# A change to a kernel

A Trainium2 kernel in raw Bass. Each change is traced through the code before it is run; then its result is given, and at the end why.

## The inputs

From the reference program:

~~~python
kernel_name = 'mk_adaln_d2_jaxref_r8_ca90e5'
~~~

The reference program's inputs, by name, type and shape:

~~~text
L0_attn_hidden_states: float32 [8, 256, 128]
L0_attn_Wq: float32 [128, 128]
L0_attn_bq: float32 [128]
L0_attn_Wv: float32 [128, 128]
L0_attn_bv: float32 [128]
L0_attn_anomaly_matrix: float32 [128, 128]
L0_ffn_router_w: float32 [128, 8]
L0_ffn_router_b: float32 [8]
L0_ffn_sw1: float32 [128, 256]
L0_ffn_sb1: float32 [256]
L0_ffn_sw2: float32 [256, 128]
L0_ffn_sb2: float32 [128]
L0_ffn_rw1: float32 [8, 128, 256]
L0_ffn_rb1: float32 [8, 256]
L0_ffn_rw2: float32 [8, 256, 128]
L0_ffn_rb2: float32 [8, 128]
L0_c: float32 [8, 128]
L0_wmod: float32 [128, 768]
L1_attn_Wq: float32 [128, 128]
L1_attn_bq: float32 [128]
L1_attn_Wk: float32 [128, 128]
L1_attn_bk: float32 [128]
L1_attn_Wv: float32 [128, 128]
L1_attn_bv: float32 [128]
L1_attn_temperature: float32 [16, 1, 1]
L1_ffn_gate_w: float32 [8, 128]
L1_ffn_w_gate: float32 [8, 128, 176]
L1_ffn_w_up: float32 [8, 128, 176]
L1_ffn_w_down: float32 [8, 176, 128]
L1_ffn_sw_gate: float32 [128, 176]
L1_ffn_sw_up: float32 [128, 176]
L1_ffn_sw_down: float32 [176, 128]
L1_ffn_shared_gate_w: float32 [1, 128]
L1_c: float32 [8, 128]
L1_wmod: float32 [128, 768]
~~~

## The kernel

This version passes the check below. Parts that the changes do not touch are left out, as marked.

~~~python
from contextlib import ExitStack
import concourse.bass as bass
from concourse import mybir
D = 128
B, S = 8, 256
TOK = B * S
NT = TOK // D
TPB = S // D
NP = B // 2
TPP = NT // NP
PT = TOK // NP
E = 8
H0 = 256
C0 = H0 // D
# ... lines 15 to 29 left out
def two_block_adaln(nc, a, out, scratch):
    fp32, fp32r = mybir.dt.float32, mybir.dt.float32r
    bf16, u32 = mybir.dt.bfloat16, mybir.dt.uint32
    ACT, ALU, AX = mybir.ActivationFunctionType, mybir.AluOpType, mybir.AxisListType
    with ExitStack() as ctx:
        def sb(name, shape, dt=fp32):
            return ctx.enter_context(nc.sbuf_tensor(name, shape, dt))
        def sem(name):
            return ctx.enter_context(nc.semaphore(name))
        X = sb("X", [128, NT, D])
# ... lines 40 to 45 left out
        with ExitStack() as early:
# ... lines 47 to 49 left out
            PRT = sb_early("PRT", [128, B, TPB, S])
            tqT = sb_early("tqT", [128, TOK])
            V = sb_early("V", [128, NT, D])
            w0q = sb_early("w0q", [128, D]); w0v = sb_early("w0v", [128, D]); w0a = sb_early("w0a", [128, D])
            b0v = sb_early("b0v", [128, D])
            mrow0 = sb_early("mrow0", [128, B, D])
# ... lines 56 to 59 left out
        ident = sb("ident", [128, 128])
        ones = sb("ones", [128, 128])
        iota = sb("iota", [128, E])
# ... lines 63 to 70 left out
        hidh = sb("hidh", [128, 3, PT], fp32r)
        hidl = sb("hidl", [128, 3, PT], fp32r)
        O = sb("O", [128, 2, GPB, S])
        def ex1(g, j):
            return EX[:, g % 4, j, :] if g % 4 < 3 else EX3[:, j, :]
        stage1 = tmp[:, :, :].rearrange("p r n -> p (r n)")[:, 0:FP]
# ... lines 77 to 83 stand in the diff
        rw1 = sb("rw1", [128, E + 1])
        WH = sb("WH", [128, 3 * FP], fp32r)
        WL = sb("WL", [128, 3 * FP], fp32r)
        wmod = sb("wmod", [128, 2, 6 * D])
        act_out = wmod[:, :, :].rearrange("p l n -> p (l n)").rearrange("p (r n) -> p r n", r=3)
        cT = sb("cT", [128, 2, B]); scT = sb("scT", [128, 2, B])
        G = sb("G", [128, GR, PT])
        mrow1 = sb("mrow1", [128, B, D])
        mcol = sb("mcol", [128, 2, 6, B])
        gtmc = sb("gtmc", [128, 2, B])
        st = sb("st", [128, NT, 6]); mv = sb("mv", [128, 4, NT, 2])
        ve = sb("ve", [128, 4, NT]); rstd = sb("rstd", [128, 4, NT])
# ... lines 96 to 102 stand in the diff
        lg = sb("lg", [128, RP, E + 1]); ld = sb("ld", [128, RP, E + 1]); ex = sb("ex", [128, RP, E + 1])
        nmr = sb("nmr", [128, RP]); top = sb("top", [128, RP, 8]); tix = sb("tix", [128, RP, 8], u32)
# ... lines 105 to 111 stand in the diff
        nm1 = sb("nm1", [128, 4, HPG, 2]); Z1 = sb("Z1", [128, 4, HPG, 2])
# ... lines 113 to 120 stand in the diff
                 "s0_ps", "nm0_ready", "p0_ready", "pt_ps", "pt_sb", "c0_ps", "c0_read", "x0_ready",
                 "w0_high", "w0_low", "zeroed", "stage_loaded", "w1_high", "w1_low",
# ... lines 123 to 127 left out
                 "o1_ready", "gated", "x1_ready", "v_step", "pool_const"]
        for k in range(4):
            names += [f"ve_ready{k}", f"rstd_ready{k}", f"xn_ready{k}", f"xt_ps{k}", f"xt_sb{k}"]
        s = {n: sem(n) for n in names}
        ld_x = [sem(f"ld_x{p}") for p in range(NP)]
        kv_out = [sem(f"kv_out{r}") for r in range(KVR)]
        kv_in = [sem(f"kv_in{p}") for p in range(NP)]
        ao_out = [sem(f"ao_out{b}") for b in range(B)]
# ... lines 136 to 141 stand in the diff
            return v.rearrange("(p n) -> p n", n=n)
        def tiles(p):
# ... lines 144 to 148 left out
        def cols(p):
            return slice(PT * p, PT * p + PT)
        def block0(i):
            return (i + E * C0) % STEPS0
# ... lines 153 to 157 left out
            return 1 if q < NP * E else len(experts_of(q - NP * E))
        def gates_loaded(q):
# ... lines 160 to 199 stand in the diff
            load(b1q[:, :], per_partition(a["L1_attn_bq"], 1), "ld_w1")
            load(b1k, a["L1_attn_bk"].partition_broadcast(128), "ld_w1")
            load(temp[:, :], a["tempT"], "ld_w1")
            load(rw1[:, 0:E], a["gate_wT"], "ld_r1")
            load(rw1[:, E:E + 1], a["shared_gateT"], "ld_r1")
            def load_experts_1(w):
                sp.wait_ge(s["zeroed"], w + 1)
                if w < 2:
                    routed, shared = (("L1_ffn_w_gate", "L1_ffn_sw_gate"), ("L1_ffn_w_up", "L1_ffn_sw_up"))[w]
                    sp.dma_start(stage1[:, 0:E * H1].rearrange("p (e i) -> p e i", e=E),
                                 a[routed].rearrange("e d i -> d e i")).then_inc(s["stage_loaded"], 16)
                    sp.dma_start(stage1[:, E * H1:F1], a[shared]).then_inc(s["stage_loaded"], 16)
                else:
# ... lines 213 to 217 left out
                    sp.dma_start(down[:, n, :], a["L1_ffn_sw_down"][0:D, :]).then_inc(s["stage_loaded"], 16)
                    sp.dma_start(down[0:H1 - D, n + 1, :], a["L1_ffn_sw_down"][D:H1, :]
                                 ).then_inc(s["stage_loaded"], 16)
            def gates_store(n):
                sp.wait_ge(s["wt_sb"], n + 1)
                sp.dma_start(scratch["gw"][n, 0:E + n // NP, :], WT[0:E + n // NP, n % 2, :]).then_inc(gw_out, 16)
            def gate_load(q):
# ... lines 225 to 228 left out
                if first:
                    sp.wait_ge(gw_out, 16 * (n + 1))
                if q >= GR:
                    sp.wait_ge(s["bc_read"], gates_used(q - GR))
# ... lines 233 to 242 left out
            def kv_store(p, part=None):
                for t in tiles(p) if part is None else tiles(p)[2 * part:2 * part + 2]:
                    sp.wait_ge(s["kvs_ready"], t + 1)
                    sp.dma_start(scratch["kv"][:, t * D:(t + 1) * D, :].rearrange("o p c -> p o c"),
                                 kvs[:, t % KVR, :, :].bitcast(fp32)).then_inc(kv_out[t % KVR], 16)
            def kv_load(p, heads=range(HPG)):
                for r in range(KVR):
                    sp.wait_ge(kv_out[r], 16 * TPP * (p + 1) // KVR)
                if p >= 2:
                    sp.wait_ge(s["s1_ps"], HPG * GPP * (p - 1))
# ... lines 253 to 259 left out
            def attention_out(b):
                sp.wait_ge(s["o1_ready"], GPB * (b + 1))
                for j in range(HPG):
                    dst = scratch["ao"][b * S:(b + 1) * S, :].rearrange(
                        "(g j d h) c -> j d g (h c)", j=HPG, d=DH, h=2)[j]
                    sp.dma_start(dst, O[32 * j:32 * j + DH, b % 2, :, :]).then_inc(ao_out[b], 16)
                sp.wait_ge(ao_out[b], 16 * HPG)
# ... lines 267 to 269 left out
            def store_rows(p):
                sp.wait_ge(s["z_read"], NP + p + 1)
                sp.dma_start(out.rearrange("(t p) d -> p t d", p=128)[:, TPP * p:TPP * p + TPP, :],
                             X[:, TPP * p:TPP * p + TPP, :]).then_inc(stored, 16)
# ... lines 274 to 317 left out
            sp.wait_ge(stored, 16 * NP)
        @block.gpsimd
        def _(pool):
# ... lines 321 to 327 stand in the diff
                nc.gpsimd.tensor_tensor(rstd[:, k, ts], ve[:, k, ts], mhalf[:, 0:TPP], ALU.pow
                                        ).then_inc(s[f"rstd_ready{k}"], 1)
            def norm(p):
                pool.wait_ge(s["ss_ready"], p + 1)
                ts = slice(TPP * p, TPP * p + TPP)
                nc.gpsimd.tensor_tensor(nrm[:, ts], ss[:, ts], phalf[:, 0:TPP], ALU.pow
                                        ).then_inc(s["nrm_ready"], 1)
            def add_attention0(b):
                pool.wait_ge(s["c0_read"], b + 1)
                ts = slice(TPB * b, TPB * b + TPB)
                nc.gpsimd.tensor_tensor(X[:, ts, :], X[:, ts, :], ctmp[:, b % 2, :, :], ALU.add
                                        ).then_inc(s["x0_ready"], 1)
            def low_weights(n):
                pool.wait_ge(s["w0_high"], n + 1)
                c = slice(4 * D * n, 4 * D * n + 4 * D)
                nc.gpsimd.tensor_tensor(WL[:, c], stage0[:, c], WH[:, c].bitcast(fp32), ALU.subtract
                                        ).then_inc(s["w0_low"], 1)
            def low_input(l, p):
                n = NP * l + p
                pool.wait_ge(s["xh_ready"], n + 1)
# ... lines 348 to 371 stand in the diff
                    pool.wait_ge(s["down_done"], u - 2)
                nc.gpsimd.tensor_tensor(hidl[:, u % 3, :], source, hidh[:, u % 3, :].bitcast(fp32), ALU.subtract
                                        ).then_inc(s["low_ready"], 1)
            for u in range(NP * STEPS0):
                p, i = divmod(u, STEPS0)
                low_part(u, act_out[:, u % 3, :] if i < C0 else hidf0[:, u % 4, :])
# ... lines 378 to 413 left out
            def attention_residual(b):
# ... lines 415 to 420 left out
                nc.gpsimd.tensor_tensor(X[:, ts, :], X[:, ts, :], AO[:, ts, :], ALU.add).then_inc(s["x1_ready"], 1)
# ... lines 422 to 451 left out
        def _(dve):
            v = nc.vector
            step = [0]
            def link(ins):
                step[0] += 1
                ins.then_inc(s["v_step"], 1)
                dve.wait_ge(s["v_step"], step[0])
            def guard(dst, gate, tmp):
                v.tensor_scalar(tmp, gate, 0.0, 2.0, ALU.is_ge, ALU.mult)
                link(v.scalar_tensor_tensor(out=gate, in0=gate, scalar=-1.0, in1=gate, op0=ALU.mult, op1=ALU.max))
                link(v.tensor_scalar(gate, gate, 0.25, None, ALU.max))
                return v.scalar_tensor_tensor(out=dst, in0=tmp, scalar=-1.0, in1=gate,
                                              op0=ALU.add, op1=ALU.mult)
            def pair(p):
                return slice(TPP * p, TPP * p + TPP)
            def ln_stats(k, p, half=None):
# ... lines 468 to 482 left out
            def ln_apply(k, p, half=None):
                dve.wait_ge(s[f"rstd_ready{k}"], p + 1)
                if k >= 1:
                    dve.wait_ge(s[f"xt_ps{k - 1}"], p + 1)
                for t in {None: tiles(p), 0: tiles(p)[0:2], 1: tiles(p)[2:4]}[half]:
                    last = v.tensor_scalar(SC[:, t, :], X[:, t, :], mv[:, k, t, 0:1],
                                           rstd[:, k, t:t + 1], ALU.subtract, ALU.mult)
                if half != 0:
                    last.then_inc(s[f"xn_ready{k}"], 1)
            def router_logits(l, p):
# ... lines 493 to 505 left out
            def router_weights(l, p, part):
# ... lines 507 to 555 left out
            def kv(*ts):
                for t in ts:
# ... lines 558 to 562 left out
                    v.tensor_tensor(kvf[:, t % 2, 0, :], ps[:, 0:D], b1v[:, :], ALU.add)
                    link(v.scalar_tensor_tensor(out=kvf[:, t % 2, 1, :], in0=ps[:, D:2 * D],
                                                scalar=temp[:, t % 2:t % 2 + 1], in1=b1kt[:, t % 2, :],
                                                op0=ALU.mult, op1=ALU.add))
                    link(v.tensor_copy(kvs[:, t % KVR, 0:4:2, :], kvf[:, t % 2, :, :]))
# ... lines 568 to 583 stand in the diff
            def norms(p):
                dve.wait_ge(s["nrm_ready"], p + 1)
                link(v.tensor_scalar(rn[:, pair(p)], nrm[:, pair(p)], 1e-9, None, ALU.add))
                link(v.reciprocal(rn[:, pair(p)], rn[:, pair(p)]))
                if p >= 2:
                    dve.wait_ge(s["rn_ps"], p - 1)
                v.tensor_tensor(dg[:, p % 2, :, :], ident[:, :].unsqueeze(1).broadcast_to([128, TPP, D]),
                                rn[:, pair(p)].unsqueeze(2).broadcast_to([128, TPP, D]), ALU.mult
                                ).then_inc(s["dg_ready"], 1)
            def unit_input(p):
                dve.wait_ge(s["rn_ps"], p + 1)
                v.tensor_tensor(XT[:, cols(p)], XT[:, cols(p)], P[:, bank_rn[p], :], ALU.mult
                                ).then_inc(s["xt_sb0"], 1)
            def values(p):
                dve.wait_ge(s["v0_ps"], p + 1)
                v.tensor_tensor(V[:, pair(p), :],
                                P[:, bank_v0[p], :].rearrange("p (t d) -> p t d", d=D),
                                b0v[:, :].unsqueeze(1).broadcast_to([128, TPP, D]), ALU.add).then_inc(s["v0_sb"], 1)
# ... lines 602 to 615 stand in the diff
                    t = TPB * b + i
                    last = v.scalar_tensor_tensor(out=ctmp[:, b % 2, i, :], in0=P[:, bank_c0(b), i * D:(i + 1) * D],
                                                  scalar=nz[:, t:t + 1], in1=mrow0[:, b, :],
                                                  op0=ALU.mult, op1=ALU.mult)
                last.then_inc(s["c0_read"], 1)
            def statistics0(p):
# ... lines 622 to 674 stand in the diff
                p, i = divmod(u, STEPS0)
                if i >= C0:
                    q = p * E + i // C0 - 1
# ... lines 678 to 681 left out
                    v.tensor_tensor(hidf0[:, u % 4, :], P[:, bank_up(u), :], G[:, q % GR, :],
                                    ALU.mult).then_inc(s["bc_read"], 1)
# ... lines 684 to 693 left out
                if p >= 1:
# ... lines 695 to 702 left out
                    if i == 17 and p == 1:
                        dve.wait_ge(s["ld_w1"], 16 * N_LD["ld_w1"])
# ... lines 705 to 711 left out
            def maxima(g, h):
                bank = bank_s1(g, 2 * h)
                dve.wait_ge(s["s1_ps"], HPG * g + 2 * h + 2)
                v.tensor_reduce(nm1[:, g % 4, 2 * h:2 * h + 2, :],
                                P[:, bank:bank + 2, :].rearrange("p j (h s) -> p (j h) s", h=2),
                                AX.X, ALU.max, negate=True).then_inc(s["nm1_ready"], 1)
# ... lines 718 to 767 left out
            for n in range(NP * C1):
# ... lines 769 to 778 left out
                v.tensor_tensor(hidf[:, n % 2, :], P[:, bank_u(n), :], G[:, q % GR, :],
                                ALU.mult).then_inc(s["bc_read"], 1)
# ... lines 781 to 787 left out
                if p in (0, 1) and i in (5, 7):
                    ln_stats(3, p + 2, i // 2 - 2)
# ... lines 790 to 796 left out
        @block.scalar
# ... lines 798 to 806 stand in the diff
                for h in range(2):
                    b = 2 * p + h
                    last = sc.activation(XT[:, b * S:(b + 1) * S], P[:, bank_xt0[p], h * S:(h + 1) * S],
                                         ACT.Identity, bias=mcol[:, 0, 0, b:b + 1], scale=mcol[:, 0, 1, b:b + 1])
                last.then_inc(s["hh_ready"], 1)
                act.wait_ge(s["hh_ready"], 2 * p + 1)
                sc.activation(HH[:, cols(p)], XT[:, cols(p)], ACT.Square).then_inc(s["hh_ready"], 1)
            def high_weights(n):
                c = slice(4 * D * n, 4 * D * n + 4 * D)
                sc.activation(WH[:, c], stage0[:, c], ACT.Copy).then_inc(s["w0_high"], 1)
            def queries0(p):
                act.wait_ge(s["q0_ps"], p + 1)
# ... lines 819 to 830 stand in the diff
                for h in range(2):
                    b = 2 * p + h
                    last = sc.activation(XT[:, b * S:(b + 1) * S], P[:, MISC, h * S:(h + 1) * S], ACT.Identity,
                                         bias=mcol[:, l, m, b:b + 1], scale=mcol[:, l, m + 1, b:b + 1])
                last.then_inc(s[f"xt_sb{k}"], 1)
            def high_input(l, p):
# ... lines 837 to 839 left out
                sc.activation(XH[:, p % 2, :], XT[:, cols(p)], ACT.Copy).then_inc(s["xh_ready"], 1)
            def router_exp(l, p):
                act.wait_ge(s["rd_ready"], NP * l + p + 1)
# ... lines 843 to 889 stand in the diff
                sc.activation(qT[:, cols(p)], P[:, MISC, :], ACT.Identity, bias=b1q[:, :]).then_inc(s["q1_sb"], 1)
            def high_part(u, source):
                if u >= 3:
                    act.wait_ge(s["down_done"], u - 2)
                sc.activation(hidh[:, u % 3, :], source, ACT.Copy).then_inc(s["high_ready"], 1)
            act.wait_ge(s["ld_b"], 16 * N_LD["ld_b"])
            act.wait_ge(s["ld_w1"], 16 * N_LD["ld_w1"])
            def high0(u):
                p, i = divmod(u, STEPS0)
                if i >= C0:
                    act.wait_ge(s["bc_read"], p * E * C0 + i - C0 + 1)
# ... lines 901 to 904 left out
            for u in range(NP * STEPS0):
# ... lines 906 to 908 left out
                if i < C0 and p >= 1:
                    act.wait_ge(s["low_ready"], (p - 1) * STEPS0 + C0)
                sc.activation(act_out[:, u % 3, :] if i < C0 else P[:, bank_up(u), :], P[:, bank_up(u), :], ACT.Gelu,
                              bias=ub0[:, e, c:c + 1]).then_inc(s["act_ready"], 1)
# ... lines 913 to 956 left out
            def high1(n):
                act.wait_ge(s["bc_read"], NP * E * C0 + n + 1)
                high_part(base + n, hidf[:, n % 2, :])
            for n in range(NP * C1):
# ... lines 961 to 966 left out
                sc.activation(act_out[:, n % 3, :], P[:, bank_g(n), :], ACT.Silu).then_inc(s["gact_ready"], 1)
# ... lines 968 to 982 left out
        def _(pe):
            mm = nc.tensor.matmul
            reader = {}
            def claim(bank, who, value):
                if bank in reader:
                    pe.wait_ge(*reader[bank])
                reader[bank] = (s[who], value)
            def split_mm(bank, w, m, xh, xl, start, stop):
# ... lines 991 to 1001 stand in the diff
                pe.wait_ge(s[f"xn_ready{k}"], p + 1)
                claim(bank, f"xt_sb{k}", p + 1)
                for i, t in enumerate(tiles(p)):
                    last = nc.tensor.transpose(P[:, bank, i * D:(i + 1) * D], SC[:, t, :], ident[:, :])
                last.then_inc(s[f"xt_ps{k}"], 1)
# ... lines 1007 to 1019 stand in the diff
                pe.wait_ge(s["hh_ready"], 2 * p + 2)
                claim(bank_ss[p], "ss_ready", p + 1)
                for i, t in enumerate(tiles(p)):
                    last = mm(P[:, bank_ss[p], i:i + 1], HH[:, t * D:(t + 1) * D], ones[:, 0:1], start=True, stop=True)
                last.then_inc(s["ss_ps"], 1)
            def norms(p):
                pe.wait_ge(s["dg_ready"], p + 1)
                claim(bank_rn[p], "xt_sb0", p + 1)
                mm(P[:, bank_rn[p], :], ones[:, :], dg[:, p % 2, :, :].rearrange("p t d -> p (t d)"),
                   start=True, stop=True).then_inc(s["rn_ps"], 1)
            def project_q0(p):
                pe.wait_ge(s["xt_sb0"], p + 1)
                claim(bank_q0[p], "q0_sb", p + 1)
                mm(P[:, bank_q0[p], :], w0q[:, :], XT[:, cols(p)], start=True, stop=True).then_inc(s["q0_ps"], 1)
            def project_v0(p):
                claim(bank_v0[p], "v0_sb", p + 1)
                for i, t in enumerate(tiles(p)):
                    last = mm(P[:, bank_v0[p], i * D:(i + 1) * D], XT[:, t * D:(t + 1) * D], w0v[:, :],
                              start=True, stop=True)
                last.then_inc(s["v0_ps"], 1)
            def anomaly_queries(p):
                pe.wait_ge(s["q0_sb"], p + 1)
                claim(bank_tq[p], "tq_sb", p + 1)
                mm(P[:, bank_tq[p], :], w0a[:, :], qT[:, cols(p)], start=True, stop=True).then_inc(s["tq_ps"], 1)
            def scores0(b):
                pe.wait_ge(s["tq_sb"], b // 2 + 1)
# ... lines 1046 to 1051 left out
            def transpose_numerators(b):
                pe.wait_ge(s["p0_ready"], TPB * (b + 1))
                claim(bank_pt(b), "pt_sb", b + 1)
                for j in range(TPB):
                    for i in range(TPB):
                        last = nc.tensor.transpose(P[:, bank_pt(b), j * S + i * D:j * S + (i + 1) * D],
                                                   PR[:, TPB * b + i, j * D:(j + 1) * D], ident[:, :])
                last.then_inc(s["pt_ps"], 1)
            def context0(b):
                pe.wait_ge(s["pt_sb"], b + 1)
                pe.wait_ge(s["v0_sb"], b // 2 + 1)
                claim(bank_c0(b), "c0_read", b + 1)
                for i in range(TPB):
                    for j in range(TPB):
                        last = mm(P[:, bank_c0(b), i * D:(i + 1) * D], PRT[:, b, j, i * D:(i + 1) * D],
                                  V[:, TPB * b + j, :], start=(j == 0), stop=(j == TPB - 1))
                last.then_inc(s["c0_ps"], 1)
# ... lines 1069 to 1092 left out
            def project_q(p):
                pe.wait_ge(s["xt_sb2"], p + 1)
                claim(MISC, "q1_sb", p + 1)
                mm(P[:, MISC, :], w1q[:, :], XT[:, cols(p)], start=True, stop=True).then_inc(s["q1_ps"], 1)
            def project_kv(n):
                claim(bank_kv(n), "kvs_ready", 2 * n + 2)
                for i in range(2):
                    t = 2 * n + i
                    last = mm(P[:, bank_kv(n), i * 2 * D:(i + 1) * 2 * D], XT[:, t * D:(t + 1) * D],
# ... lines 1102 to 1153 stand in the diff
            pe.wait_ge(s["ld_w1"], 16 * N_LD["ld_w1"])
            def down0(u):
# ... lines 1156 to 1158 left out
                if i == 0:
                    claim(bank_y0[p], "y_sb", p + 1)
                pe.wait_ge(s["high_ready"], u + 1)
                pe.wait_ge(s["low_ready"], u + 1)
                last = split_mm(bank_y0[p], (STEPS0 + block0(i)) * D, D, hidh[:, u % 3, :], hidl[:, u % 3, :],
                                i == 0, i == STEPS0 - 1)
# ... lines 1165 to 1171 stand in the diff
                    pe.wait_ge(s["xl_ready"], p + 1)
                if i < C0:
                    claim(bank_up(u), "act_ready", u + 1)
                else:
                    claim(bank_up(u), "bc_read", p * E * C0 + i - C0 + 1)
# ... lines 1177 to 1229 left out
            for g in range(NG):
# ... lines 1231 to 1243 left out
                if g == 9:
                    pe.wait_ge(s["ld_r1"], 16 * N_LD["ld_r1"])
# ... lines 1246 to 1294 left out
                    tokens_back(1, p - 1)
# ... lines 1296 to 1309 stand in the diff
bank_y1 = [5, 4, 5, 4]
# ... lines 1311 to 1314 left out
def bank_s0(b):
    return b % 2
def bank_pt(b):
    return 2 + b % 2
# ... lines 1319 to 1331 left out
def kernel(**inputs):
# ... lines 1333 to 1344 left out
    put("ub0T", ub.reshape((E + 1) * C0, D).T)
# ... lines 1346 to 1348 left out
    put("ident", np.eye(128, dtype=np.float32))
    put("iota", np.arange(E, dtype=np.float32))
    nc = bacc.Bacc("TRN2", target_bir_lowering=False, num_devices=1, dynamic_dma_scratch_size=8192)
    aps = {n: nc.dram_tensor(f"in_{n}", v.shape, mybir.dt.float32, kind="ExternalInput").ap()
# ... lines 1353 to 1358 stand in the diff
    r = run(nc, [{f"in_{n}": v for n, v in arrays.items()}], core_ids=[0])
    return r.results[0]["out"].reshape(B, S, D)
~~~

## The check

Each version is built for the chip and then run in the instruction-level simulator with its race detector on. The run must end, and the outputs must be finite and agree with the reference within bounds. A version can fail by a data race, a semaphore race, a deadlock, NaN or inf, wrong values, a read of memory that it has not written, or a refusal by the build. The simulator fills memory that was never written with NaN and refuses most reads of bytes that still belong to an earlier tile.

## Change 1, to the kernel above

~~~diff
--- before.py
+++ after.py
@@ -77,7 +77,7 @@
         b0q = sb("b0q", [128, 1])
         rw0 = sb("rw0", [128, E]); rb0 = sb("rb0", [128, E])
         ub0 = sb("ub0", [128, E + 1, C0]); sb2 = sb("sb2", [128, 1])
-        db0 = sb("db0", [E, D])
+        db0 = sb("db0", [128, D])
         w1q = sb("w1q", [128, D]); w1vk = sb("w1vk", [128, 2 * D]); b1q = sb("b1q", [128, 1])
         b1v = sb("b1v", [128, D]); b1kt = sb("b1kt", [128, 2, D])
         temp = sb("temp", [128, 2])
@@ -96,7 +96,7 @@
         mhalf = sb("mhalf", [128, NT]); phalf = sb("phalf", [128, NT])
         dg = tmp[:, 0:4:3, :].rearrange("p r (t d) -> p r t d", d=D); ss = sb("ss", [128, NT]); nrm = sb("nrm", [128, NT])
         rn = sb("rn", [128, NT])
-        nm0 = sb("nm0", [128, NT]); nms0 = sb("nms0", [128, NT]); Z0 = sb("Z0", [128, NT])
+        nm0 = sb("nm0", [128, NT]); warm = sb("warm", [128, 1]); gr = sb("gr", [B, 2 * D]); grt = sb("grt", [B, 2 * D]); Z0 = sb("Z0", [128, NT])
         nz = sb("nz", [128, NT])
         ctmp = tmp[:, 1, :].rearrange("p (r t d) -> p r t d", r=2, d=D)
         RP = 2 * TPP
@@ -105,7 +105,7 @@
         tif = sb("tif", [128, RP, 2]); tden = sb("tden", [128, RP]); trc = sb("trc", [128, RP])
         tw = sb("tw", [128, RP, 2]); oh = sb("oh", [128, RP, 2, E])
         W = sb("W", [128, RP, E + 1]); res = sb("res", [128, RP, E + 1])
-        WT = sb("WT", [E + 1, 2, PT])
+        WT = sb("WT", [128, 2, PT])
         kvf = sb("kvf", [128, 2, 2, D])
         b1k = kvf[:, 0, 0, :]
         kvs = sb("kvs", [128, KVR, 4, D], fp32r)
@@ -113,8 +113,8 @@
         rz1 = sb("rz1", [128, 4, HPG, 2])
         qs4 = sb("qs4", [128, 2, HPG, 2, HPG, DH])
         P = ctx.enter_context(nc.psum_tensor("P", [128, 8, PT], fp32))
-        names = ["ld_c", "ld_b", "ld_w0", "ld_f0", "ld_w1", "ld_r1", "ld_m1", "silu_done",
-                 "mod_ps", "mod_sb", "mod_done", "gates_ready", "gate_ps", "gate_sb",
+        names = ["ld_c", "ld_i", "ld_mod", "ld_b", "ld_w0", "ld_v0", "ld_f0", "ld_w1", "ld_r1", "silu_done",
+                 "mod_ps", "mod_sb", "mod_done", "gates_ready", "gate_ps", "gate_sb", "rows_ready", "rows_out", "wt_clear",
                  "ss_ps", "ss_ready",
                  "hh_ready", "nrm_ready", "dg_ready", "rn_ps",
                  "q0_ps", "q0_sb", "v0_ps", "v0_sb", "tq_ps", "tq_sb",
@@ -136,6 +136,7 @@
         ao_in = [sem(f"ao_in{b}") for b in range(B)]
         stored = sem("stored")
         gw_out = sem("gw_out")
+        mrow_in = [sem(f"mrow_in{l}") for l in range(2)]
         gate_in = [sem(f"gate_in{r}") for r in range(GR)]
         block = ctx.enter_context(nc.Block())
         def per_partition(v, n):
@@ -160,40 +161,51 @@
             return 16 * sum(gate_loads(m) for m in range(q % GR, q + 1, GR))
         def gates_used(q):
             return C0 * (q + 1) if q < NP * E else NP * E * C0 + q - NP * E + 1
-        N_LD = {"ld_c": 3, "ld_m1": 2, "ld_b": 5, "ld_w0": 7, "ld_f0": 4, "ld_w1": 6, "ld_r1": 2}
+        N_LD = {"ld_c": 3, "ld_i": 1, "ld_mod": 2, "ld_b": 7, "ld_w0": 3, "ld_v0": 2, "ld_f0": 4, "ld_w1": 6, "ld_r1": 2}
         @block.sync
         def _(sp):
             def load(dst, src, name):
                 sp.dma_start(dst, src).then_inc(s[name], 16)
-            for p in range(NP):
+            def load_x(p):
                 sp.dma_start(X[:, TPP * p:TPP * p + TPP, :],
                              a["x"].rearrange("(t p) d -> p t d", p=128)[:, TPP * p:TPP * p + TPP, :]
                              ).then_inc(ld_x[p], 16)
-                if p == 0:
-                    load(cT[:, 0, :], a["c0T"], "ld_c")
-                    load(wmod[:, 0, :], a["L0_wmod"], "ld_c")
-                    load(ident[:, :], a["ident"], "ld_c")
-                if p == 1:
-                    load(cT[:, 1, :], a["c1T"], "ld_m1")
-                    load(wmod[:, 1, :], a["L1_wmod"], "ld_m1")
-            load(iota[:, :], a["iota"].partition_broadcast(128), "ld_b")
-            load(rb0[:, :], a["L0_ffn_router_b"].partition_broadcast(128), "ld_b")
-            load(ub0[:, :, :], a["ub0T"].rearrange("p (e c) -> p e c", c=C0), "ld_b")
-            load(sb2[:, :], per_partition(a["L0_ffn_sb2"], 1), "ld_b")
-            load(db0[:, :], a["L0_ffn_rb2"], "ld_b")
+            load_x(0)
+            load(cT[:, 0, :], a["c0T"], "ld_c")
+            load(cT[:, 1, :], a["c1T"], "ld_c")
+            load(wmod[:, 0, 0:2 * D], a["L0_wmod"][:, 0:2 * D], "ld_c")
+            load(ident[:, :], a["ident"], "ld_i")
+            load_x(1)
+            load(wmod[:, 0, 2 * D:6 * D], a["L0_wmod"][:, 2 * D:6 * D], "ld_mod")
+            load_x(2)
+            load(wmod[:, 1, :], a["L1_wmod"], "ld_mod")
             load(w0q[:, :], a["WqT0"], "ld_w0")
-            load(w0v[:, :], a["WvT0"], "ld_w0")
+            load(b0q[:, :], per_partition(a["L0_attn_bq"], 1), "ld_w0")
             load(w0a[:, :], a["L0_attn_anomaly_matrix"], "ld_w0")
-            load(b0q[:, :], per_partition(a["L0_attn_bq"], 1), "ld_w0")
-            load(b0v[:, :], a["L0_attn_bv"].partition_broadcast(128), "ld_w0")
-            load(rw0[:, :], a["L0_ffn_router_w"], "ld_w0")
-            load(b1v[:, :], a["L1_attn_bv"].partition_broadcast(128), "ld_w0")
+            load_x(3)
+            load(w0v[:, :], a["WvT0"], "ld_v0")
+            load(b0v[:, :], a["L0_attn_bv"].partition_broadcast(128), "ld_v0")
             ups = stage0[:, 0:STEPS0 * D].rearrange("p (e h) -> p e h", e=E + 1)
             downs = stage0[:, STEPS0 * D:].rearrange("p (e c d) -> p e c d", e=E + 1, c=C0)
             load(ups[:, 0:E, :], a["L0_ffn_rw1"].rearrange("e d h -> d e h"), "ld_f0")
             load(ups[:, E, :], a["L0_ffn_sw1"], "ld_f0")
             load(downs[:, 0:E, :, :], a["L0_ffn_rw2"].rearrange("e (c p) d -> p e c d", p=128), "ld_f0")
             load(downs[:, E, :, :], a["L0_ffn_sw2"].rearrange("(c p) d -> p c d", p=128), "ld_f0")
+            load(rw0[:, :], a["L0_ffn_router_w"], "ld_b")
+            load(b1v[:, :], a["L1_attn_bv"].partition_broadcast(128), "ld_b")
+            load(iota[:, :], a["iota"].partition_broadcast(128), "ld_b")
+            load(rb0[:, :], a["L0_ffn_router_b"].partition_broadcast(128), "ld_b")
+            load(ub0[:, :, :], a["ub0T"].rearrange("p (e c) -> p e c", c=C0), "ld_b")
+            load(sb2[:, :], per_partition(a["L0_ffn_sb2"], 1), "ld_b")
+            sp.wait_ge(s["pool_const"], 4)
+            load(db0[0:E, :], a["L0_ffn_rb2"], "ld_b")
+            sp.wait_ge(s["rows_ready"], 1)
+            sp.dma_start(scratch["gr"].rearrange("l b d -> b l d"), gr[:, :].rearrange("b (l d) -> b l d", l=2)
+                         ).then_inc(s["rows_out"], 16)
+            sp.wait_ge(s["rows_out"], 16)
+            for l, dst in ((0, mrow0), (1, mrow1)):
+                sp.dma_start(dst[:, :, :].rearrange("p b d -> p (b d)"),
+                             scratch["gr"][l].rearrange("b d -> (b d)").partition_broadcast(D)).then_inc(mrow_in[l], 16)
             load(w1q[:, :], a["L1_attn_Wq"], "ld_w1")
             load(w1vk[:, 0:D], a["L1_attn_Wv"], "ld_w1")
             load(w1vk[:, D:2 * D], a["L1_attn_Wk"], "ld_w1")
@@ -321,7 +333,8 @@
             nc.gpsimd.memset(mhalf[:, :], -0.5).then_inc(s["pool_const"], 1)
             nc.gpsimd.memset(phalf[:, :], 0.5).then_inc(s["pool_const"], 1)
             nc.gpsimd.memset(ones[:, :], 1.0).then_inc(s["pool_const"], 1)
-            pool.wait_ge(s["pool_const"], 3)
+            nc.gpsimd.memset(db0[:, :], 0.0).then_inc(s["pool_const"], 1)
+            pool.wait_ge(s["pool_const"], 4)
             def root(k, p):
                 pool.wait_ge(s[f"ve_ready{k}"], p + 1)
                 ts = slice(TPP * p, TPP * p + TPP)
@@ -348,24 +361,27 @@
                 nc.gpsimd.tensor_tensor(XL[:, p % 2, :], XT[:, cols(p)], XH[:, p % 2, :].bitcast(fp32), ALU.subtract
                                         ).then_inc(s["xl_ready"], 1)
             root(0, 0)
+            nc.gpsimd.memset(WT[:, :, :], 0.0).then_inc(s["wt_clear"], 1)
             root(0, 1)
+            norm(0)
             root(0, 2)
-            norm(0)
+            norm(1)
             root(0, 3)
-            for p in range(1, NP):
-                norm(p)
-            for n in range(3):
-                low_weights(n)
+            norm(2)
+            low_weights(0)
+            norm(3)
+            low_weights(1)
+            low_weights(2)
             for b in range(B):
-                if b == B - 3:
+                add_attention0(b)
+                if b == 1:
+                    root(1, 0)
+                if b == 3:
+                    root(1, 1)
+                if b < 6:
+                    low_weights(3 + b)
+                if b == 4:
                     low_input(0, 0)
-                if b + 3 <= B:
-                    low_weights(b + 3)
-                add_attention0(b)
-                if b == 2:
-                    root(1, 0)
-                if b == 4:
-                    root(1, 1)
             def low_part(u, source):
                 pool.wait_ge(s["high_ready"], u + 1)
                 if u >= 3:
@@ -568,16 +584,23 @@
                     v.tensor_tensor(kvs[:, t % KVR, 1:4:2, :], kvf[:, t % 2, :, :],
                                     kvs[:, t % KVR, 0:4:2, :].bitcast(fp32), ALU.subtract
                                     ).then_inc(s["kvs_ready"], 1)
-            def modulation(l):
-                dve.wait_ge(s["mod_ps"], l + 1)
-                v.tensor_copy(mcol[:, l, :, :], P[:, bank_mod[l], 0:6 * B].rearrange("p (m b) -> p m b", m=6)
+            def modulation(k):
+                l, m0, m1 = ((0, 0, 2), (0, 2, 6), (1, 0, 6))[k]
+                dve.wait_ge(s["mod_ps"], k + 1)
+                v.tensor_copy(mcol[:, l, m0:m1, :], P[:, bank_mod[k], 0:(m1 - m0) * B].rearrange("p (m b) -> p m b", b=B)
                               ).then_inc(s["mod_sb"], 1)
-                dve.wait_ge(s["mod_sb"], l + 1)
-                for m in (1, 4):
+                dve.wait_ge(s["mod_sb"], k + 1)
+                for m in ((1,), (4,), (1, 4))[k]:
                     last = v.tensor_scalar(mcol[:, l, m, :], mcol[:, l, m, :], 1.0, None, ALU.add)
                 last.then_inc(s["mod_done"], 1)
-                guard(mcol[:, l, 2:6:3, :], mcol[:, l, 2:6:3, :], gtmc[:, :, :]).then_inc(s["gates_ready"], 1)
-                dve.wait_ge(s["gates_ready"], l + 1)
+                if k >= 1:
+                    guard(mcol[:, l, 5, :], mcol[:, l, 5, :], gtmc[:, 0, :]).then_inc(s["gates_ready"], 1)
+                    dve.wait_ge(s["gates_ready"], k)
+            def gate_rows():
+                dve.wait_ge(s["gate_ps"], 1)
+                v.tensor_copy(gr[:, :], P[0:B, BANK_ROWS, 0:2 * D]).then_inc(s["gate_sb"], 1)
+                dve.wait_ge(s["gate_sb"], 1)
+                guard(gr[:, :], gr[:, :], grt[:, :]).then_inc(s["rows_ready"], 1)
             def squares_sum(p):
                 dve.wait_ge(s["ss_ps"], p + 1)
                 v.tensor_copy(ss[:, pair(p)], P[:, bank_ss[p], 0:TPP]).then_inc(s["ss_ready"], 1)
@@ -602,14 +625,14 @@
             def maxima0(b):
                 dve.wait_ge(s["s0_ps"], b + 1)
                 ts = slice(TPB * b, TPB * b + TPB)
-                link(v.reduce_max(nm0[:, ts], P[:, bank_s0(b), :].rearrange("p (i t) -> p i t", i=TPB), AX.X))
-                v.tensor_scalar(nms0[:, ts], nm0[:, ts], -(D ** -0.5), None, ALU.mult).then_inc(s["nm0_ready"], 1)
+                v.tensor_reduce(nm0[:, ts], P[:, bank_s0(b), :].rearrange("p (i t) -> p i t", i=TPB),
+                                AX.X, ALU.max, negate=True).then_inc(s["nm0_ready"], 1)
             def context0(b):
                 dve.wait_ge(s["c0_ps"], b + 1)
                 ts = slice(TPB * b, TPB * b + TPB)
                 link(v.reciprocal(nz[:, ts], Z0[:, ts]))
                 link(v.tensor_tensor(nz[:, ts], nz[:, ts], nrm[:, ts], ALU.mult))
-                dve.wait_ge(s["gate_sb"], 2)
+                dve.wait_ge(mrow_in[0], 16)
                 if b >= 2:
                     dve.wait_ge(s["x0_ready"], b - 1)
                 for i in range(TPB):
@@ -622,53 +645,57 @@
                 dve.wait_ge(ld_x[p], 16)
                 ln_stats(0, p)
             statistics0(0)
+            modulation(0)
             ln_apply(0, 0)
             statistics0(1)
-            modulation(0)
+            modulation(1)
             ln_apply(0, 1)
+            squares_sum(0)
             statistics0(2)
-            squares_sum(0)
+            norms(0)
             ln_apply(0, 2)
-            norms(0)
+            unit_input(0)
+            squares_sum(1)
             statistics0(3)
-            squares_sum(1)
+            norms(1)
             ln_apply(0, 3)
-            unit_input(0)
-            norms(1)
             squares_sum(2)
-            dve.wait_ge(s["ld_w0"], 16 * N_LD["ld_w0"])
+            modulation(2)
+            gate_rows()
+            dve.wait_ge(s["ld_v0"], 16 * N_LD["ld_v0"])
             values(0)
-            unit_input(1)
-            squares_sum(3)
-            norms(2)
-            norms(3)
-            values(1)
-            for b in range(B + 4):
+            for b in range(B + 2):
                 if b < B:
                     maxima0(b)
                 if b == 0:
+                    unit_input(1)
+                    norms(2)
+                    squares_sum(3)
+                if b == 1:
+                    values(1)
                     unit_input(2)
-                    modulation(1)
                 if b == 2:
+                    norms(3)
+                if b == 3:
                     unit_input(3)
-                if b in (3, 4):
-                    values(b - 1)
-                if b >= 4:
-                    context0(b - 4)
+                if b == 5:
+                    ln_apply(1, 0)
+                if b in (4, 6):
+                    values(b // 2)
+                if b == 7:
+                    dve.wait_ge(s["ld_b"], 16 * N_LD["ld_b"])
+                    router_logits(0, 0)
+                if b == 8:
+                    router_weights(0, 0, 0)
+                    router_weights(0, 0, 1)
+                if b == 9:
+                    router_weights(0, 0, 2)
+                if b >= 2:
+                    context0(b - 2)
+                if b == 4:
+                    ln_stats(1, 0)
                 if b == 6:
-                    ln_stats(1, 0)
-                if b == 7:
-                    ln_apply(1, 0)
-                if b == 3:
-                    dve.wait_ge(s["ld_b"], 16 * N_LD["ld_b"])
-                if b == 8:
                     ln_stats(1, 1)
-                if b == 9:
-                    router_logits(0, 0)
-                if b >= 10:
-                    router_weights(0, 0, 2 * b - 20)
-                    if b == 10:
-                        router_weights(0, 0, 1)
             ln_apply(1, 1)
             dve.wait_ge(s["x0_ready"], B)
             for u in range(NP * STEPS0):
@@ -798,9 +825,9 @@
         def _(act):
             sc = nc.scalar
             act.wait_ge(s["ld_c"], 16 * N_LD["ld_c"])
-            sc.activation(scT[:, 0, :], cT[:, 0, :], ACT.Silu).then_inc(s["silu_done"], 1)
-            act.wait_ge(s["ld_m1"], 16 * N_LD["ld_m1"])
-            sc.activation(scT[:, 1, :], cT[:, 1, :], ACT.Silu).then_inc(s["silu_done"], 1)
+            sc.activation(scT[:, :, :], cT[:, :, :], ACT.Silu).then_inc(s["silu_done"], 1)
+            act.wait_ge(s["pool_const"], 3)
+            sc.activation(warm[:, :], ones[:, 0:1], ACT.Exp)
             def modulate0(p):
                 act.wait_ge(s["xt_ps0"], p + 1)
                 act.wait_ge(s["mod_done"], 1)
@@ -819,12 +846,7 @@
                 sc.activation(qT[:, cols(p)], P[:, bank_q0[p], :], ACT.Identity, bias=b0q[:, :]).then_inc(s["q0_sb"], 1)
             def anomaly_queries(p):
                 act.wait_ge(s["tq_ps"], p + 1)
-                sc.activation(tqT[:, cols(p)], P[:, bank_tq[p], :], ACT.Copy).then_inc(s["tq_sb"], 1)
-            def gate_rows(h):
-                act.wait_ge(s["gate_ps"], h + 1)
-                sc.activation((mrow0, mrow1)[h // 2][:, 4 * (h % 2):4 * (h % 2) + 4, :],
-                              P[:, bank_gate[h], :].rearrange("p (b d) -> p b d", d=D), ACT.Copy
-                              ).then_inc(s["gate_sb"], 1)
+                sc.activation(tqT[:, cols(p)], P[:, bank_tq[p], :], ACT.Copy, scale=D ** -0.5).then_inc(s["tq_sb"], 1)
             def modulate(k, p):
                 l, m = ((0, 3), (1, 0), (1, 3))[k - 1]
                 act.wait_ge(s[f"xt_ps{k}"], p + 1)
@@ -843,47 +865,41 @@
                 sc.activation(ex[:, half(p), 0:E + l], ld[:, half(p), 0:E + l], ACT.Exp).then_inc(s["rex_ready"], 1)
             def weights_out(l, p):
                 n, n9 = NP * l + p, E + l
+                act.wait_ge(s["wt_clear"], 1)
                 act.wait_ge(s["wt_ps"], n + 1)
                 sc.activation(WT[0:n9, p % 2, :], P[0:n9, MISC, :], ACT.Copy).then_inc(s["wt_sb"], 1)
-            for p in range(NP):
-                modulate0(p)
+            modulate0(0)
+            modulate0(1)
+            modulate0(2)
             act.wait_ge(s["ld_w0"], 16 * N_LD["ld_w0"])
             queries0(0)
-            act.wait_ge(s["ld_f0"], 16 * N_LD["ld_f0"])
-            high_weights(0)
-            high_weights(1)
+            modulate0(3)
             anomaly_queries(0)
-            queries0(1)
-            high_weights(2)
-            for b in range(B + 3):
-                if b == 1:
-                    anomaly_queries(1)
+            for b in range(B + 1):
                 if b < B:
                     act.wait_ge(s["nm0_ready"], b + 1)
                     for i in range(TPB):
                         t = TPB * b + i
                         sc.activation(PR[:, t, :], P[:, bank_s0(b), i * S:(i + 1) * S], ACT.Exp,
-                                      bias=nms0[:, t:t + 1], scale=D ** -0.5,
-                                      accum_out=Z0[:, t:t + 1]).then_inc(s["p0_ready"], 1)
-                if b in (1, 3):
-                    queries0(2 + b // 2)
-                if b in (0, 1):
-                    gate_rows(b)
+                                      bias=nm0[:, t:t + 1], accum_out=Z0[:, t:t + 1]).then_inc(s["p0_ready"], 1)
+                if b in (0, 2, 4):
+                    queries0(1 + b // 2)
+                if b in (1, 3, 5):
+                    anomaly_queries(1 + b // 2)
                 if b == 6:
-                    gate_rows(2)
-                    gate_rows(3)
-                if b in (2, 4):
-                    anomaly_queries(1 + b // 2)
-                if b + 3 <= B:
-                    high_weights(b + 3)
-                if 2 <= b < B + 2:
-                    act.wait_ge(s["pt_ps"], b - 1)
-                    sc.activation(PRT[:, b - 2, :, :], P[:, bank_pt(b - 2), :].rearrange("p (j q) -> p j q", j=TPB),
-                                  ACT.Copy).then_inc(s["pt_sb"], 1)
-                if b == 8:
                     modulate(1, 0)
                     high_input(0, 0)
-                if b == 10:
+                if b >= 1:
+                    act.wait_ge(s["pt_ps"], b)
+                    sc.activation(PRT[:, b - 1, :, :], P[:, bank_pt(b - 1), :].rearrange("p (j q) -> p j q", j=TPB),
+                                  ACT.Copy).then_inc(s["pt_sb"], 1)
+                if b == 0:
+                    act.wait_ge(s["ld_f0"], 16 * N_LD["ld_f0"])
+                if b < 2:
+                    high_weights(b)
+                if 1 <= b < B:
+                    high_weights(b + 1)
+                if b == 8:
                     router_exp(0, 0)
             def queries_out(p):
                 act.wait_ge(s["q1_ps"], p + 1)
@@ -991,11 +1007,14 @@
                 mm(P[:, bank, :], WH[:, w:w + m], xh, start=start, stop=False)
                 mm(P[:, bank, :], WL[:, w:w + m], xh, start=False, stop=False)
                 return mm(P[:, bank, :], WH[:, w:w + m], xl, start=False, stop=stop)
-            def modulation(l):
-                pe.wait_ge(s["silu_done"], l + 1)
-                claim(bank_mod[l], "mod_sb", l + 1)
-                for m in range(6):
-                    last = mm(P[:, bank_mod[l], m * B:(m + 1) * B], wmod[:, l, m * D:(m + 1) * D],
+            def modulation(k):
+                l, m0, m1 = ((0, 0, 2), (0, 2, 6), (1, 0, 6))[k]
+                pe.wait_ge(s["silu_done"], 1)
+                if k >= 1:
+                    pe.wait_ge(s["ld_mod"], 16 * N_LD["ld_mod"])
+                claim(bank_mod[k], "mod_sb", k + 1)
+                for m in range(m0, m1):
+                    last = mm(P[:, bank_mod[k], (m - m0) * B:(m - m0 + 1) * B], wmod[:, l, m * D:(m + 1) * D],
                               scT[:, l, :], start=True, stop=True)
                 last.then_inc(s["mod_ps"], 1)
             def transpose_tokens(k, p, bank):
@@ -1007,13 +1026,11 @@
             def transpose0(p):
                 transpose_tokens(0, p, bank_xt0[p])
                 reader[bank_xt0[p]] = (s["hh_ready"], 2 * p + 1)
-            def gate_rows(h):
-                pe.wait_ge(s["gates_ready"], h // 2 + 1)
-                claim(bank_gate[h], "gate_sb", h + 1)
-                for i in range(4):
-                    last = mm(P[:, bank_gate[h], i * D:(i + 1) * D],
-                              mcol[:, h // 2, 2, 4 * (h % 2) + i:4 * (h % 2) + i + 1].broadcast_to([128, 128]),
-                              ident[:, :], start=True, stop=True)
+            def gate_rows():
+                claim(BANK_ROWS, "gate_sb", 1)
+                for l in range(2):
+                    last = mm(P[0:B, BANK_ROWS, l * D:(l + 1) * D], scT[:, l, :], wmod[:, l, 2 * D:3 * D],
+                              start=True, stop=True)
                 last.then_inc(s["gate_ps"], 1)
             def squares_sum(p):
                 pe.wait_ge(s["pool_const"], 3)
@@ -1102,52 +1119,49 @@
                               w1vk[:, :], start=True, stop=True)
                 last.then_inc(s["kv_ps"], 1)
             modulation(0)
+            pe.wait_ge(s["ld_i"], 16 * N_LD["ld_i"])
             transpose0(0)
+            modulation(1)
+            squares_sum(0)
             transpose0(1)
-            squares_sum(0)
-            transpose0(2)
+            modulation(2)
+            gate_rows()
             norms(0)
             squares_sum(1)
-            transpose0(3)
+            transpose0(2)
             pe.wait_ge(s["ld_w0"], 16 * N_LD["ld_w0"])
             project_q0(0)
             squares_sum(2)
+            anomaly_queries(0)
+            transpose0(3)
+            pe.wait_ge(s["ld_v0"], 16 * N_LD["ld_v0"])
             project_v0(0)
             norms(1)
-            anomaly_queries(0)
-            squares_sum(3)
-            project_q0(1)
-            project_v0(1)
-            modulation(1)
-            for b in range(B + 3):
+            for b in range(B + 2):
                 if b < B:
                     scores0(b)
                 if b == 0:
-                    anomaly_queries(1)
-                    norms(2)
+                    squares_sum(3)
+                if b in (0, 2, 4):
+                    project_q0(1 + b // 2)
+                if b in (1, 3, 5):
+                    anomaly_queries(1 + b // 2)
                 if b == 1:
-                    project_q0(2)
-                    norms(3)
-                if b in (0, 1):
-                    gate_rows(b)
+                    project_v0(1)
                 if b == 6:
-                    gate_rows(2)
-                    gate_rows(3)
-                if b == 2:
+                    project_v0(3)
+                if 1 <= b < B + 1:
+                    transpose_numerators(b - 1)
+                if b in (1, 3):
+                    norms(2 + b // 2)
+                if b == 4:
                     project_v0(2)
-                if b == 3:
-                    project_q0(3)
-                if 2 <= b < B + 2:
-                    transpose_numerators(b - 2)
-                if b in (2, 4):
-                    anomaly_queries(1 + b // 2)
-                if b == 3:
-                    project_v0(3)
-                if b >= 3:
-                    context0(b - 3)
-                if b == 8:
+                if b >= 2:
+                    context0(b - 2)
+                if b == 5:
                     transpose_tokens(1, 0, MISC)
-                if b == 9:
+                if b == 6:
+                    pe.wait_ge(s["ld_b"], 16 * N_LD["ld_b"])
                     route(0, 0)
             pe.wait_ge(s["w0_low"], -(-STEPS0 // 4))
             pe.wait_ge(s["ld_b"], 16 * N_LD["ld_b"])
@@ -1165,7 +1179,7 @@
                 last.then_inc(s["down_done"], 1)
                 if i == C0:
                     pe.wait_ge(s["wt_sb"], p + 1)
-                    mm(P[:, bank_y0[p], :], db0[:, :], WT[0:E, p % 2, :], start=False, stop=False)
+                    mm(P[:, bank_y0[p], :], db0[:, :], WT[:, p % 2, :], start=False, stop=False)
             for u in range(NP * STEPS0):
                 p, i = divmod(u, STEPS0)
                 if i == 0:
@@ -1296,14 +1310,14 @@
             for n in range(NP * C1 - LAG, NP * C1):
                 down1(n)
             tokens_back(1, NP - 1)
-bank_xt0 = [4, 5, 6, 7]
-bank_ss = [0, 1, 2, 3]
-bank_rn = [4, 5, 6, 5]
-bank_q0 = [0, 1, 7, 5]
-bank_v0 = [2, 3, 6, 7]
-bank_tq = [4, 5, 7, 6]
-bank_mod = [0, 2]
-bank_gate = [7, 4, 6, 7]
+bank_xt0 = [4, 5, 6, 5]
+bank_ss = [2, 1, 2, 2]
+bank_rn = [7, 7, 7, 6]
+bank_q0 = [4, 4, 6, 7]
+bank_v0 = [3, 5, 6, 6]
+bank_tq = [6, 6, 7, 7]
+bank_mod = [0, 1, 3]
+BANK_ROWS = 0
 MISC = 7
 BANK_C1 = 6
 bank_y0 = [5, 6, 5, 6]
@@ -1353,6 +1367,7 @@
            for n, v in arrays.items()}
     out = nc.dram_tensor("out", (TOK, D), mybir.dt.float32, kind="ExternalOutput").ap()
     scratch = {"kv": nc.dram_tensor("kv_parts", (4, TOK, D), mybir.dt.float32, kind="Internal").ap(),
+               "gr": nc.dram_tensor("gate_cols", (2, B, D), mybir.dt.float32, kind="Internal").ap(),
                "gw": nc.dram_tensor("gate_rows", (2 * NP, E + 1, PT), mybir.dt.float32, kind="Internal").ap(),
                "ao": nc.dram_tensor("attention_rows", (TOK, D), mybir.dt.float32, kind="Internal").ap()}
     two_block_adaln(nc, aps, out, scratch)
~~~

### Trace

1. Hunks in order.
- `db0` and `WT` grow to 128 partitions. `nms0` goes; `warm`, `gr`, `grt` are new.
- New semaphores: `ld_i`, `ld_mod`, `ld_v0`, `rows_ready`, `rows_out`, `wt_clear`, `mrow_in`. `ld_m1` goes.
- SP: loads regrouped; `gr` goes through DRAM into `mrow0` and `mrow1`.
- Pool: memsets of `db0` and `WT`; schedule reordered.
- DVE: `modulation(k)` in three parts, `gate_rows`, negated max, new order.
- ACT: one Silu, a warm Exp, the scale moved to the `tqT` copy, new order.
- PE: `modulation(k)`, `gate_rows`, a 128-row `db0` matmul, new order.
- New bank tables; scratch "gr".

2. Load counts against `N_LD`. ld_c: cT0, cT1, wmod part = 3. ld_i 1. ld_mod 2. ld_w0: w0q, b0q, w0a = 3. ld_v0 2. ld_f0 4. ld_b: rw0, b1v, iota, rb0, ub0, sb2, db0 = 7. All agree, and each wait is for the full count.

3. `pool_const`. The count now reaches 4, yet PE keeps and ACT adds `wait_ge(s["pool_const"], 3)` before reading `ones`. Can 3 be met without the `ones` memset? The increments sit on mhalf, phalf, ones, db0, in that order, on one queue. The Trainium skill, "TensorE: Matmul & The Clock Gate", gives GPSIMD a strict FIFO per Q7 core. Each core therefore ends its share of `ones` before its share of `db0`, and the third completion covers `ones`. The db0 load follows `sp.wait_ge(s["pool_const"], 4)`.

4. `WT`. The memset increments `wt_clear`, and `weights_out` waits on it before writing rows 0:n9. The PE read of all 128 rows follows `wt_sb`. In layer 0, rows 8 to 127 are zero in both `WT` and `db0`, so the product is unchanged.

5. PE bank claims, with the reader each claim waits for.
- Bank 0: mod(0); gate_rows waits mod_sb 1. `scores0(0)` would wait gate_sb 1, but its claim lines are left out.
- Bank 1: mod(1); ss(1) waits mod_sb 2.
- Bank 2: ss(0), ss(2), ss(3), then numerators(0) waits ss_ready 4.
- Bank 3: mod(2); v0(0) waits mod_sb 3; numerators(1) waits v0_sb 1.
- Bank 4: xt(0); q0(0) waits hh_ready 1; q0(1) waits q0_sb 1.
- Bank 5: xt(1); xt(3) waits hh_ready 3; v0(1) waits hh_ready 7.
- Bank 6: xt(2), tq(0), tq(1), q0(2) at b=2, rn(3) at b=3, v0(2) at b=4, v0(3) at b=6.
- Bank 7: rn(0), rn(1), rn(2) at b=1, tq(2) at b=3, q0(3) at b=4, tq(3) at b=5, `transpose_tokens(1,0)`, route.
Every printed reuse goes through `claim`. `bank_c0` is left out.

6. Deadlock, prologue. PE's v0(0) needs DVE `modulation(2)`. Before it, DVE needs rn_ps 1, ss_ps 3 and rstd 4. PE issues `norms(0)` and `squares_sum(2)` ahead of v0(0). Pool runs root(0,3) after norm(1), which needs DVE ss(1), placed before `statistics0(3)`. PE `transpose0(3)` needs `ln_apply(0,3)`, and the DVE and Pool work ahead of it needs only earlier PE work. ACT's modulate0(3) follows queries0(0), and PE's `anomaly_queries(0)` needs only q0_sb 1. No cycle forms.

7. Deadlock, loop.
- b=0: PE ss(3) needs hh_ready 8, given before the ACT loop. q0(1) needs DVE `unit_input(1)` at b=0, after maxima0(0).
- b=1: PE `norms(2)` needs DVE `norms(2)`, hence Pool norm(2), which needs only ss(2).
- b=2: PE q0(2) needs `unit_input(2)` at DVE b=1. DVE `norms(3)` needs Pool norm(3), behind `low_weights(0)`. That needs ACT `high_weights(0)` at b=0 and ld_f0, issued before any SP wait.
- b=3: tq(2) needs ACT queries0(2) at b=2. `norms(3)` is met. PE context0(1) needs v0_sb 1.
- b=4: q0(3) claims bank 7 on tq_sb 3 (ACT b=3). context0(2) needs values(1) from DVE b=1.
- b=5: the transpose needs `ln_apply(1,0)`, so root(1,0), which follows add_attention0(1) and `low_weights(3)`. ACT issues high(3) at b=2; in general high(n) comes at b=n-1.
- b=6: context0(4) needs values(2) from DVE b=4. v0(3) claims on v0_sb 3.
- Pool's `low_input(0,0)` at b=4 needs ACT b=6. DVE context0(7) at b=9 needs x0_ready 6, reachable after it.
High weights 0 to 8 and low weights 0 to 8 are nine each. The loop drains.

8. Shared `tmp`. `dg` uses rows 0 and 3 and `ctmp` row 1, so they are disjoint. `dg` reuse is held by `rn_ps >= p-1`.

9. Gate rows. `scT[:, l, :]` is 128×8 and gives out[b, d] on partitions 0:8, which equals the old column transposed. No bias enters either form. All guard operands start at partition 0. The first `tensor_scalar` of `guard` has no link of its own, but two linked instructions lie before `tmp` is read. `gtmc[:,0,:]` reuse follows `gates_ready`. The SP chain is rows_ready, store, rows_out 16, then the loads. DVE waits `mrow_in[0]`.

10. Who waits for `mrow1`? Its writer is now a DMA that increments `mrow_in[1]`. The diff holds only one use, `dve.wait_ge(mrow_in[0], 16)`. `mrow_in` is a new name, so no unchanged line can wait on index 1. Before the change, `mrow1` was written by ACT `gate_rows(2)` and `gate_rows(3)` at b=6. Later ACT increments then ordered it before any layer-1 reader, so the reader needed no wait of its own. A leftover `gate_sb >= 4` wait would now hang, since `gate_sb` only reaches 1.

11. Does anything else order that DMA? Later SP loads complete on `ld_w1`, which DVE, PE and ACT wait on. The Trainium skill, "DMA: Bandwidth & Descriptors", states that completion is not FIFO per issuing engine and that only the full semaphore count shows a DMA's data has landed. It also notes that a semaphore write is strongly ordered behind earlier writes of the same SDMA engine. That may save the values on silicon, but it gives the program no wait on this transfer. The reader of `mrow1` is left out (layer-1 gating, near `attention_residual`). The tensor is loaded for use, and no wait covers it. The DMA write and the read are unordered.

12. Other removed waits. `b1v` and `rw0` moved to ld_b. PE waits ld_b before route at b=6, and DVE waits at b=7, before `kv`. The PE waits `ld_i` before using `ident`; DVE `norms` reads it after ss_ps, downstream of that wait. ACT's `modulate(1,0)` reads `mcol[:,0,3:5]` and its wait lines are left out. DVE's nm0_ready increments come after modulation(1) and (2) in any case.

13. Values. exp(s·c − max(s·c)) with c folded into `tqT` equals the old form. The scale on the Copy is an immediate, consistent with func(scale·in + bias). `wmod` aliases `act_out`, and its last read, in gate_rows, precedes all FFN work through gate_sb. The new SBUF tensors add about 2 KiB per partition; the total cannot be formed.

14. Weighing. The counts, banks and schedule close on the printed lines. The missing wait on `mrow_in[1]` holds on every schedule and is met in layer 1. A leftover `gate_sb` wait, or a refusal on space, is possible but unseen. The forecast is that the race detector reports the `mrow1` DMA write against its first layer-1 read.

Verdict before the run: it fails with a data race (chance of passing: 17 in 100).

### Result

The version passed the check. It also gave the right result on a Trainium2 chip.

## Why change 1 passed

A near version read memory that it had not written:

~~~text
RuntimeError: Attempt to read data for sbuf tensor WH (id: 47) accessed memory that's uninitialized
~~~

From that version to this one:

~~~diff
--- before.py
+++ after.py
@@ -896,8 +896,8 @@
                 if b == 0:
                     act.wait_ge(s["ld_f0"], 16 * N_LD["ld_f0"])
-                if b < B:
+                if b < 2:
                     high_weights(b)
-                if b == 1:
-                    high_weights(B)
+                if 1 <= b < B:
+                    high_weights(b + 1)
                 if b == 8:
                     router_exp(0, 0)
~~~

The weak point is `w0_high`, a plain count. Pool's `low_weights(n)` runs `pool.wait_ge(s["w0_high"], n + 1)` and reads block n of `WH`. The rule comes from the code: the count names block n only if ACT writes the blocks in index order.

Here `if b < 2: high_weights(b)` and `if 1 <= b < B: high_weights(b + 1)` give block 0 at b=0, blocks 1 and 2 at b=1, 3 at b=2, up to 8 at b=7. That is nine blocks, in order.

The near version wrote 0, 1, 8, 2, …, 7. Its third increment came from `high_weights(B)`, so `low_weights(2)` could read columns 1024:1536 before `high_weights(2)` wrote them. The message names uninitialized `WH` but not the reader, so that pair is likely.

The unwaited `mrow_in[1]` did not fail. The Trainium skill, "DMA: Bandwidth & Descriptors", says each engine's semaphore write lands after that engine's earlier writes, and that a 128-partition transfer uses all 16 engines. `load(w1q[:, :], ...)` follows the `mrow1` load on SP with 128 partitions, so the full `ld_w1` count, awaited by DVE, ACT and PE, likely covers `mrow1`. A version isolating this was not run, and how the detector models it is not printed. The chip run was right but cannot by itself prove the ordering.

The trace in hindsight. Step 11 went wrong. It cited the strongly ordered semaphore write, then dismissed it: "That may save the values on silicon, but it gives the program no wait on this transfer." It assumed that the detector accepts only a DMA's own semaphore, and never worked out the engine count. The page's counterexample is a later one-engine DMA behind a 16-engine one. The printed `load(w1q[:, :], a["L1_attn_Wq"], "ld_w1")` has 128 partitions and follows the `mrow1` load, and the waits for `16 * N_LD["ld_w1"]` (96) are printed for three engines.

Step 14 then called the gap certain "on every schedule", although the reader was unseen. The missing wait stands in the passing version.

Step 7's "high(n) comes at b=n-1" holds only for n ≥ 2; blocks 0 and 1 come at b=0 and b=1. That step counted "nine each" for deadlock and never tied the order of the blocks to the `n + 1` wait.

Two smaller slips changed nothing. Step 6 said that PE's `anomaly_queries(0)` "needs only q0_sb 1", but its claim of bank 6 also waits for hh_ready 5, from `modulate0(2)`, which ACT runs before `queries0(0)`. Step 12 said that the wait lines of `modulate(1,0)` are left out, but the function is printed whole, and its only wait is `act.wait_ge(s[f"xt_ps{k}"], p + 1)`.

To carry over. When a reschedule moves producers that share a counting semaphore, list their indices in issue order and check that count n+1 still means block n is written. Before calling a DMA with no wait of its own a race, check whether a later 128-partition DMA from the same queue has its full count awaited ahead of the reader.
